# A change to a kernel

A Trainium2 kernel in raw Bass. Each change is traced through the code before it is run; then its result is given, and at the end why.

## The inputs

From the reference program:

~~~python
kernel_name = 'mk_conv_attn_hybrid_d4_conv_nchw512_r2_e3ce12'
~~~

The reference program's inputs, by name, type and shape:

~~~text
x: float32 [4, 256, 32, 32]
L0_conv_g_w: float32 [1, 256]
L0_conv_g_b: float32 [1]
L0_conv_theta_w: float32 [1, 256]
L0_conv_theta_b: float32 [1]
L0_conv_phi_w: float32 [1, 256]
L0_conv_phi_b: float32 [1]
L0_conv_w_w: float32 [256, 1]
L0_conv_w_b: float32 [256]
L0_conv_bn_gamma: float32 [256]
L0_conv_bn_beta: float32 [256]
L0_conv_bn_mean: float32 [256]
L0_conv_bn_var: float32 [256]
L0_conv_fc1_w: float32 [32, 256]
L0_conv_fc2_w: float32 [256, 32]
L1_conv_Wq: float32 [256, 256]
L1_conv_Wkv: float32 [512, 256]
L1_conv_Wo: float32 [256, 256]
L1_conv_bo: float32 [256]
L2_attn_ip_w: float32 [256, 256]
L2_attn_ip_b: float32 [256]
L2_attn_fw_ln_g: float32 [2, 256]
L2_attn_fw_ln_b: float32 [2, 256]
L2_attn_fw_slow_w: float32 [2, 776, 256]
L2_attn_fw_out_w: float32 [2, 256, 256]
L2_attn_ff_ln_g: float32 [256]
L2_attn_ff_ln_b: float32 [256]
L2_attn_ff_w1: float32 [1024, 256]
L2_attn_ff_b1: float32 [1024]
L2_attn_ff_w2: float32 [256, 1024]
L2_attn_ff_b2: float32 [256]
L2_ffn_input_patterns: float32 [1024, 256]
L2_ffn_process_input_weights: float32 [512, 1024]
L2_ffn_process_values: float32 [512, 128]
L2_ffn_output_input_weights: float32 [1024, 128]
L2_ffn_output_patterns: float32 [1024, 256]
L3_attn_w_qkv: float32 [256, 768]
L3_attn_conv_w: float32 [8, 8]
L3_attn_conv_b: float32 [8]
L3_attn_bn_gamma: float32 [8]
L3_attn_bn_beta: float32 [8]
L3_attn_w_out: float32 [256, 256]
L3_attn_b_out: float32 [256]
L3_ffn_w1: float32 [8, 256, 512]
L3_ffn_b1: float32 [8, 512]
L3_ffn_w2: float32 [8, 512, 256]
L3_ffn_b2: float32 [8, 256]
L3_ffn_wg: float32 [256, 8]
L3_ffn_bg: float32 [8]
~~~

## The kernel

This version passes the check below. Parts that the changes do not touch are left out, as marked.

~~~python
from contextlib import ExitStack
import concourse.bass as bass
from concourse import mybir
ALU = mybir.AluOpType
ACT = mybir.ActivationFunctionType
AX = mybir.AxisListType
F32 = mybir.dt.float32
P = 128
B, C, HW = 4, 256, 1024
T = B * HW
CH = C // P
GROUP = 512
NG = T // GROUP
TILE = 128
NT = T // TILE
HEADS, DH = 8, 32
# ... lines 17 to 22 left out
class Steps:
    def __init__(self, eng, sem):
        self.eng, self.sem, self.n = eng, sem, 0
    def clear(self):
        self.eng.sem_clear(self.sem)
        self.n = 0
    def mark(self, ins):
        ins.then_inc(self.sem, 1)
        self.n += 1
    def sync(self):
        self.eng.wait_ge(self.sem, self.n)
    def done(self, ins):
        ins.then_inc(self.sem, 1)
        self.n += 1
        self.eng.wait_ge(self.sem, self.n)
# ... lines 38 to 45 left out
        self.X = self.sb("X", [P, CH, T])
# ... lines 47 to 50 left out
        self.psum = ctx.enter_context(nc.psum_tensor("psum", [P, 8, 512], F32))
        self.bank = [self.psum[:, i, :] for i in range(8)]
    def sb(self, name, shape, ctx=None):
        return (ctx or self.ctx).enter_context(self.nc.sbuf_tensor(name, shape, F32))
# ... lines 55 to 58 left out
    def credit(eng, sem, n):
        eng.sem_inc(sem, n)
# ... lines 61 to 64 left out
    def const(self, name, lo=0, hi=P):
        return self.K[lo:hi, CONST[name], :]
# ... lines 67 to 86 left out
    nc, d, X = k.nc, k.d, k.X
# ... lines 88 to 90 left out
        sb = lambda n, s: k.sb(n, s, ctx)
# ... lines 92 to 107 left out
        st = sb("c_st", [P, CH, 2, 6])
# ... lines 109 to 119 left out
        s_w, s_map, s_th, s_pool, s_fc1, s_hid, s_fc2, s_exp, s_gst, s_gavg, s_gvar, s_gsd, s_pg, s_img = (
            k.sem("s_c_" + n) for n in "w map th pool fc1 hid fc2 exp gst gavg gvar gsd pg img".split())
        s_var, s_std, s_vps, s_vm, s_ops, s_om, s_dch = (
            k.sem("s_c_" + n) for n in "var std vps vm ops om dch".split())
        bank = k.bank
# ... lines 125 to 273 left out
def norm_stage(k, name, src, dst, gain=None, shift=None):
# ... lines 275 to 277 left out
        sq = k.sb(f"{name}_sq", [P, 2, CH, GROUP], ctx)
        var = k.sb(f"{name}_var", [P, 2, GROUP], ctx)
        rstd = k.sb(f"{name}_rstd", [P, 2, GROUP], ctx)
        s_mean, s_cen, s_sq, s_msq, s_var, s_std, s_dch = (
            k.sem(f"s_{name}_{n}") for n in "mean cen sq msq var std dch".split())
        bank = k.bank
# ... lines 284 to 345 left out
def dense_stage(k, name, w_dram, src, dst, bias=None, add=False):
# ... lines 347 to 349 left out
        s_w, s_mm, s_out = (k.sem(f"s_{name}_{n}") for n in "w mm out".split())
        bank = k.bank
# ... lines 352 to 384 left out
def ffn_stage(k, H, Y):
# ... lines 386 to 388 left out
    with ExitStack() as ctx:
# ... lines 390 to 393 left out
        s_w, s_up, s_relu, s_down, s_out = (k.sem(f"s_ff_{n}") for n in "w up relu down out".split())
        bank = k.bank
        with nc.Block() as block:
# ... lines 397 to 422 left out
            def _(act):
                act.wait_ge(s_w, 48)
                with act.Fori(0, NG // 2) as i:
                    for u in range(2):
                        for f in range(FT):
                            act.wait_ge(s_up, i * 2 * FT + u * FT + f + 1)
                            act.activation(hid[:, u, f, :], bank[f % 4][:, :], ACT.Relu,
                                           bias=b1[:, f:f + 1]).then_inc(s_relu, 1)
# ... lines 431 to 442 left out
def fast_weight_stage(k, layer, H):
# ... lines 444 to 446 left out
    QKN = 2 * C
    with ExitStack() as ctx:
        sb = lambda n, s: k.sb(f"{n_}_{n}", s, ctx)
# ... lines 450 to 465 left out
        keep = sb("keep", [P, NT])
# ... lines 467 to 472 left out
        bank = k.bank
# ... lines 474 to 477 left out
        rows = lambda c: slice(32 * c, 32 * c + 32)
        with nc.Block() as block:
# ... lines 480 to 488 left out
            def _(pe):
                def project(i):
                    pe.wait_ge(s_staged, i + 1)
                    for b, (lo, hi) in ((0, (0, QKN)), (3, (QKN, 3 * C + HEADS))):
                        for h in range(CH):
                            mm = pe.matmul(bank[b][:, 0:hi - lo], stage[:, h, :], w[:, h, lo:hi],
                                           start=(h == 0), stop=(h == CH - 1))
                    mm.then_inc(s_proj, 1)
                def turn(i, u):
                    pe.wait_ge(s_qk, i + 1)
                    for c in range(4):
                        pe.transpose(bank[2][:, P * c:P * c + P], qk[:, u, P * c:P * c + P], k.const("ident"))
                    for c in range(2):
                        mm = pe.transpose(bank[5][:, P * c:P * c + P], rhs[:, 1, P * c:P * c + P],
                                          k.const("ident"))
                    mm.then_inc(s_tr, 1)
# ... lines 505 to 528 left out
                def propagate(i, it):
                    for g in range(2):
# ... lines 531 to 535 left out
                        src = (rk if it else r0)[g]
# ... lines 537 to 638 left out
            def _(act):
                def exponentials(i):
                    act.wait_ge(s_dif, i + 1)
                    act.activation(ex[:, :], dif[:, :], ACT.Exp)
                    act.activation(eb[:, 0, :], bank[3][:, C:C + HEADS], ACT.Exp, scale=-1.0).then_inc(s_exp, 1)
                def turned(i, u):
                    act.wait_ge(s_tr, i + 1)
                    def split(per_head, src):
                        for j in range(HG):
                            last = act.activation(per_head[rows(j), :, j, :],
                                                  src[rows(j), :].rearrange("p (g t) -> p g t", g=2), ACT.Copy)
                        last.then_inc(s_trc, 1)
                    kt, bt, qt = bank[2][:, C:QKN], bank[5][:, 0:C], bank[2][:, 0:C]
# ... lines 652 to 683 left out
            def _(dve):
# ... lines 685 to 704 left out
                def masked(i, g):
                    dve.wait_ge(s_gram, i * 2 + g + 1)
                    L, Lt = (grid(bk(g)[:, :]) for bk in (BL, BT))
                    own.mark(dve.tensor_tensor(l8t[g][:, :, :], Lt, over("m8t"), ALU.mult))
                    own.mark(dve.tensor_tensor(l8[g][:, :, :], L, over("m8"), ALU.mult))
                    own.done(dve.tensor_tensor(loff[g][:, :, :], L, over("moff"), ALU.mult))
                    dve.tensor_tensor(z1[g][:, :, :], over("ident"), l8t[g][:, :, :],
                                      ALU.subtract).then_inc(s_l8, 1)
# ... lines 713 to 840 left out
def pattern_stage(k, H, unsure):
    nc, d = k.nc, k.d
    FAR = 2.0 ** 100
    N_IN, N_PROC, N_OUT, D_PV = 1024, 512, 1024, 128
    IN, PROC, OUT = (N_IN, 128, 4, 0), (N_PROC, 64, 4, 1), (N_OUT, 128, 5, 2)
    with ExitStack() as ctx:
        sb = lambda n, s: k.sb(f"pt_{n}", s, ctx)
# ... lines 848 to 869 left out
        bank, psum = k.bank, k.psum
        flat = lambda ap: ap.rearrange("p b n -> p (b n)")
        NR = NT // 4
        X, Y = 0, 2
# ... lines 874 to 877 left out
        with nc.Block() as block:
# ... lines 879 to 920 left out
            def _(pe):
# ... lines 922 to 929 left out
                def turn(v, u, job):
                    pe.wait_ge(s_k, job + 1)
                    pe.wait_ge(s_tc, job + 1)
                    for c in range(N_IN // P):
                        mm = pe.transpose(bank[2 + c // 4][:, P * (c % 4):P * (c % 4) + P],
                                          kept[:, v + u, P * c:P * c + P], k.const("ident"))
                    mm.then_inc(s_t, 1)
                    pe.wait_ge(s_tc, job + 2)
# ... lines 938 to 992 left out
            def _(act):
                def gelu(v, u, n, src, ready, at, sig):
                    act.wait_ge(ready, at)
                    act.activation(acts[:, v + u, 0:n], src, ACT.Gelu,
                                   accum_out=total[:, v + u:v + u + 1]).then_inc(sig, 1)
# ... lines 998 to 1006 left out
                def after_process(i, v, last):
                    for u in range(2):
                        act.wait_ge(s_top, 4 * i + v + u + 1)
                        act.activation(ex[:, u, :], acts[:, v + u, 0:N_PROC], ACT.Exp,
                                       bias=top[:, u:u + 1]).then_inc(s_ex, 1)
# ... lines 1012 to 1046 left out
            def _(dve):
# ... lines 1048 to 1052 left out
                def kth_largest(v, layer):
                    n, keep, counts, row = layer
# ... lines 1055 to 1095 left out
                    both(lambda u: dve.scalar_tensor_tensor(pick[:, u, :], num[:, 0, :], near[:, u, 0:1],
                                                            best[:, u, :], ALU.is_equal, ALU.mult,
                                                            accum_out=kth[:, u, 1:2]))
# ... lines 1099 to 1101 left out
                    both(lambda u: dve.scalar_tensor_tensor(eq7[:, u, :], num[:, 1, 0:7], near[:, u, 1:2],
                                                            eq7[:, u, :], ALU.is_equal, ALU.mult,
                                                            accum_out=sg[:, u, 4:5]))
# ... lines 1105 to 1114 left out
                def process(i, v):
                    for u in range(2):
                        dve.wait_ge(s_gp, 4 * i + v + u + 2)
                        dve.tensor_reduce(top[:, u:u + 1], acts[:, v + u, 0:N_PROC], AX.X, ALU.max,
                                          negate=True).then_inc(s_top, 1)
# ... lines 1120 to 1124 left out
                    both(lambda u: dve.scalar_tensor_tensor(side[:, u, 0:N_PROC], over[:, u, 0:N_PROC], 1.0,
                                                            ex[:, u, :], ALU.mult, ALU.mult,
                                                            accum_out=tot[:, u, 0:1]))
# ... lines 1128 to 1132 left out
                def round_(i, last=False):
# ... lines 1134 to 1144 left out
                    dve.wait_ge(s_k, 8 * i + (10 if not last else 8))
# ... lines 1146 to 1151 left out
                dve.wait_ge(s_k, 2)
# ... lines 1153 to 1159 left out
def unsure_stage(k, unsure, flag):
    nc = k.nc
    s_sum, s_flag = k.sem("s_us_sum"), k.sem("s_us_flag")
    with nc.Block() as block:
        @block.tensor
        def _(pe):
# ... lines 1166 to 1168 left out
            mm.then_inc(s_sum, 1)
        @block.vector
        def _(dve):
            dve.wait_ge(s_sum, 1)
# ... lines 1173 to 1175 left out
def search_stage(k, H):
    nc, d = k.nc, k.d
    TAKEN = -(2.0 ** 100)
    N_IN, N_PROC, N_OUT, D_PV = 1024, 512, 1024, 128
    K_IN, K_PROC, K_OUT = 128, 64, 128
    with ExitStack() as ctx:
        sb = lambda n, s: k.sb(f"ps_{n}", s, ctx)
# ... lines 1183 to 1191 left out
        ex = sb("ex", [P, N_PROC]); tot = sb("tot", [P, 2])
        agg = sb("agg", [P, TILE])
        (s_w, s_staged, s_a, s_g, s_k, s_t, s_tc, s_p, s_gp, s_top, s_ex, s_kp, s_tp, s_tpc, s_ag, s_agc,
         s_o, s_go, s_ko, s_to, s_toc, s_y, s_x, s_dch) = (k.sem(f"s_ps_{n}") for n in (
             "w staged a g k t tc p gp top ex kp tp tpc ag agc o go ko to toc y x dch").split())
        bank, psum = k.bank, k.psum
        with nc.Block() as block:
            @block.sync
            def _(sp):
                for to, n in ((w_in, "pt_in"), (w_proc, "pt_proc"), (w_val, "pt_val"), (w_out, "pt_out")):
                    sp.dma_start(to[:, :, :], d[n]).then_inc(s_w, 16)
                sp.dma_start(w_oi[:, :], d["pt_oi"]).then_inc(s_w, 16)
            @block.gpsimd
            def _(pool):
                with pool.Fori(0, NT) as i:
                    pool.wait_ge(s_a, i + 1)
                    pool.tensor_copy(stage[:, :, :], H[:, :, bass.ds(i * TILE, TILE)]).then_inc(s_staged, 1)
            @block.tensor
            def _(pe):
                pe.wait_ge(s_w, 80)
                k.credit(pe, s_a, 1)
                with pe.Fori(0, NT) as i:
# ... lines 1214 to 1219 left out
                    mm.then_inc(s_a, 1)
                    pe.wait_ge(s_k, i + 1)
# ... lines 1222 to 1224 left out
                    mm.then_inc(s_t, 1)
# ... lines 1226 to 1255 left out
            def _(act):
                flat = lambda ap: ap.rearrange("p b n -> p (b n)")
                k.credit(act, s_go, 1)
                with act.Fori(0, NT) as i:
                    act.wait_ge(s_a, i + 2)
                    act.activation(acts[:, :], flat(psum[:, 0:2, :]), ACT.Gelu).then_inc(s_g, 1)
                    act.wait_ge(s_t, i + 1)
                    act.activation(flat(keptT[:, :, :]), flat(psum[:, 2:4, :]), ACT.Copy).then_inc(s_tc, 1)
# ... lines 1264 to 1266 left out
                    act.activation(ex[:, :], acts[:, 0:N_PROC], ACT.Exp, bias=top[:, 0:1]).then_inc(s_ex, 1)
                    act.wait_ge(s_tp, i + 1)
                    act.activation(flat(keptT[:, 0:4, :]), bank[5], ACT.Copy).then_inc(s_tpc, 1)
                    act.wait_ge(s_ag, i + 1)
                    act.activation(agg[:, :], bank[6][:, 0:TILE], ACT.Copy).then_inc(s_agc, 1)
                    act.wait_ge(s_o, i + 1)
                    act.activation(acts[:, :], flat(psum[:, 0:2, :]), ACT.Gelu).then_inc(s_go, 1)
                    act.wait_ge(s_to, i + 1)
                    act.activation(flat(keptT[:, :, :]), flat(psum[:, 2:4, :]), ACT.Copy).then_inc(s_toc, 1)
            @block.vector
            def _(dve):
                own = Steps(dve, s_dch)
                def take(n, count, first=None):
                    own.done(dve.memset(best[:, :], 0.0))
                    for r in range(count // 8):
                        src = (left if r else acts)[:, 0:n]
# ... lines 1283 to 1286 left out
                with dve.Fori(0, NT) as i:
# ... lines 1288 to 1290 left out
                    dve.scalar_tensor_tensor(kept[:, :], left[:, :], TAKEN, acts[:, :], ALU.is_equal,
                                             ALU.mult).then_inc(s_k, 1)
# ... lines 1293 to 1295 left out
                    dve.wait_ge(s_ex, i + 1)
# ... lines 1297 to 1299 left out
                    dve.tensor_scalar(kept[:, 0:N_PROC], kept[:, 0:N_PROC], tot[:, 1:2], None,
                                      ALU.mult).then_inc(s_kp, 1)
                    dve.wait_ge(s_go, i + 2)
                    take(N_OUT, K_OUT)
                    dve.scalar_tensor_tensor(kept[:, :], left[:, :], TAKEN, acts[:, :], ALU.is_equal,
                                             ALU.mult).then_inc(s_ko, 1)
                    dve.wait_ge(s_y, i + 1)
                    dve.tensor_copy(H[:, :, bass.ds(i * TILE, TILE)],
                                    bank[7][:, 0:CH * TILE].rearrange("p (h t) -> p h t", h=CH)).then_inc(s_x, 1)
                dve.wait_ge(s_x, NT)
@stage
def head_mixing_stage(k, H):
    nc, d = k.nc, k.d
    QT_, QB = 16, 128
# ... lines 1314 to 1351 stand in the diff
                sp.dma_start(qmask[:, :, :], d["hm_qmask"]).then_inc(s_w, 16)
                sp.dma_start(cbcol[:, :], d["hm_cbcol"]).then_inc(s_w, 16)
# ... lines 1354 to 1439 stand in the diff
                                    g = 4 * o + j
# ... lines 1441 to 1559 stand in the diff
                cb = k.V[:, VEC["conv_b"], :]
                own.done(dve.tensor_scalar(st[:, 6, :], bank[1][:, 0:CH], 1.0 / (float(B) * HW * HW), None, ALU.mult))
                own.done(dve.tensor_tensor(st[:, 6, :], st[:, 6, :], cb, ALU.subtract))
                own.done(dve.scalar_tensor_tensor(st[:, 2, :], st[:, 1, :], -2.0, st[:, 6, :], ALU.mult, ALU.add))
                own.done(dve.tensor_tensor(st[:, 2, :], st[:, 2, :], st[:, 6, :], ALU.mult))
                own.done(dve.tensor_tensor(st[:, 2, :], st[:, 2, :], st[:, 0, :], ALU.add))
                dve.tensor_scalar(st[:, 3, :], st[:, 2, :], EPS, None, ALU.add).then_inc(s_var, 1)
                dve.wait_ge(s_sd, 1)
                own.done(dve.reciprocal(st[:, 5, :], st[:, 4, :]))
                own.done(dve.tensor_tensor(st[:, 5, :], st[:, 5, :], k.V[:, VEC["bn3_gamma"], :], ALU.mult))
                own.done(dve.scalar_tensor_tensor(st[:, 6, :], st[:, 6, :], -1.0, st[:, 5, :], ALU.mult, ALU.mult))
                own.done(dve.tensor_tensor(st[:, 6, :], st[:, 6, :], k.V[:, VEC["bn3_beta"], :], ALU.add))
                for h in range(CH):
                    own.done(dve.tensor_scalar(toff[:, h, :], vsum[:, :, h], st[:, 6, h:h + 1], None, ALU.mult))
# ... lines 1574 to 1579 left out
def expert_stage(k, H):
    nc, d, X = k.nc, k.d, k.X
    E, F = 8, 512
    FT = F // P
    with ExitStack() as ctx:
        sb = lambda n, s: k.sb(f"ex_{n}", s, ctx)
# ... lines 1586 to 1588 left out
        one = sb("one", [E, E, P])
# ... lines 1590 to 1595 left out
        (s_w, s_staged, s_lg, s_lgc, s_sub, s_exp, s_gate, s_gt, s_gtc, s_bc, s_up, s_relu, s_hid, s_down, s_out,
         s_dch) = (k.sem(f"s_ex_{n}") for n in names)
        bank = k.bank
        with nc.Block() as block:
            @block.sync
            def _(sp):
                for to, n in ((wg[:, :, :], "ex_wg"), (bg[:, :], "ex_bg"), (one[:, :, :], "ex_one"),
                              (b2[:, :], "ex_b2"), (b1[:, :, :], "ex_b1"), (w1[:, :, :, :], "ex_w1"),
                              (w2[:, :, :, :], "ex_w2")):
                    sp.dma_start(to, d[n]).then_inc(s_w, 16)
            @block.gpsimd
            def _(pool):
                with pool.Fori(0, NT) as i:
                    pool.wait_ge(s_lg, i + 1)
                    pool.tensor_copy(stage[:, :, :], H[:, :, bass.ds(i * TILE, TILE)]).then_inc(s_staged, 1)
# ... lines 1611 to 1661 left out
            def _(act):
# ... lines 1663 to 1665 left out
                act.activation(ge[:, :, :], cmp_[:, :, :], ACT.Exp).then_inc(s_exp, 1)
                for c in range(NT // 4):
                    act.wait_ge(s_gt, c + 1)
                    act.activation(gT[:, GROUP * c:GROUP * c + GROUP], bank[c % 4][0:E, :], ACT.Copy).then_inc(s_gtc, 1)
                with act.Fori(0, NG) as g:
                    for e in range(E):
                        for f in range(FT):
# ... lines 1673 to 1675 left out
                            act.activation(r[:, e % 2, f, :], bank[f], ACT.Relu,
                                           bias=b1[:, e, f:f + 1]).then_inc(s_relu, 1)
# ... lines 1678 to 1724 left out
def pattern_layer(k, H):
    with ExitStack() as ctx:
        unsure = k.sb("unsure", [P, 2], ctx)
        flag = ctx.enter_context(k.nc.sbuf_tensor("flag", [1, 1], mybir.dt.int32))
# ... lines 1729 to 1731 left out
        rows = k.nc.values_load(flag[:, :], min_val=0, max_val=2 ** 20)
# ... lines 1733 to 1738 left out
def store_stage(k, out, src=None):
    nc = k.nc
    s = k.sem("s_stored")
    src = k.X if src is None else src
    with nc.Block() as block:
        @block.sync
        def _(sp):
            for h in range(CH):
                sp.dma_start(out[:, P * h:P * h + P, :].rearrange("b p n -> p b n"),
                             src[:, h, :].rearrange("p (b n) -> p b n", b=B)).then_inc(s, 16)
            sp.wait_ge(s, 16 * CH)
def program(nc, d, out):
    with ExitStack() as ctx:
# ... lines 1752 to 1754 left out
        H = k.sb("H", [P, CH, T])
# ... lines 1756 to 1779 left out
    return np.ascontiguousarray(np.stack([m[n].astype(np.float32) for n in CONST], 1))
def layout(inputs):
# ... lines 1782 to 1784 left out
    rows = lambda w: w.reshape(w.shape[0] // P, P, w.shape[1]).transpose(1, 0, 2)
# ... lines 1786 to 1812 left out
        out[f"slow{n}"] = rows(np.concatenate(cols, 0).T)
        out[f"fo{n}"] = rows(a["L2_attn_fw_out_w"][n].T)
    out["ff_w1"] = rows(a["L2_attn_ff_w1"].T)
    out["ff_w2"] = rows(a["L2_attn_ff_w2"].T)
    start = np.zeros((3, 2, 6), np.float32)
    for row, (n, slope) in enumerate(((1024, 2.884), (512, 2.884), (1024, 3.3))):
        width = 400 / (0.3989 * 0.206 * n)
        start[row, 0] = np.array([slope, 0, slope - width, 0, slope + width, 0]) / n
        start[row, 1] = [0, 0, 0, 400, 0, -400]
    out["pt_start"] = np.repeat(start[None], P, 0)
    num = np.stack([np.arange(8), np.arange(1, 9), np.array([1, -1, 0, 0, 0, 0, 0, 0])])
    out["pt_num"] = np.repeat(num[None].astype(np.float32), P, 0)
    out["pt_in"] = rows(a["L2_ffn_input_patterns"].T)
    out["pt_proc"] = rows(a["L2_ffn_process_input_weights"].T)
# ... lines 1827 to 1836 stand in the diff
    out["hm_out"] = rows(a["L3_attn_w_out"])
    out["ex_w1"] = a["L3_ffn_w1"].reshape(8, CH, P, 512).transpose(2, 0, 1, 3)
    out["ex_w2"] = a["L3_ffn_w2"].reshape(8, 4, P, C).transpose(2, 0, 1, 3)
    out["ex_b1"] = a["L3_ffn_b1"].reshape(8, 4, P).transpose(2, 0, 1)
    out["ex_b2"] = a["L3_ffn_b2"]
    out["ex_wg"] = rows(a["L3_ffn_wg"])
    out["ex_bg"] = np.repeat(a["L3_ffn_bg"][None], P, 0)
    out["ex_one"] = np.repeat(np.eye(8, dtype=np.float32)[:, :, None], P, 2)
    out["ff_b1"] = a["L2_attn_ff_b1"].reshape(-1, P).T
    return {n: np.ascontiguousarray(w) for n, w in out.items()}
def kernel(**inputs):
    import concourse.bacc as bacc
    from concourse.bass_utils import run_bass_kernel_spmd
# ... lines 1850 to 1858 left out
~~~

## The check

Each version is built for the chip and then run in the instruction-level simulator with its race detector on. The run must end, and the outputs must be finite and agree with the reference within bounds. A version can fail by a data race, a semaphore race, a deadlock, NaN or inf, wrong values, a read of memory that it has not written, or a refusal by the build. The simulator fills memory that was never written with NaN and refuses most reads of bytes that still belong to an earlier tile.

## Change 1, to the kernel above

~~~diff
--- before.py
+++ after.py
@@ -1314,38 +1314,44 @@
     NQ = QB // QT_
     NB = HW // QB
     MT = HW // P
+    NPAIR = HEADS // 2
+    TI = NB * NQ
     SCALE = float(DH) ** -0.5
     with ExitStack() as ctx:
         sb = lambda n, s: k.sb(f"hm_{n}", s, ctx)
-        w = sb("w", [P, CH, 3 * C])
+        w = sb("w", [P, CH, 2 * C])
+        wq = sb("wq", [P, CH, NPAIR, P])
         wcol = sb("wcol", [P, HEADS])
         wrow = sb("wrow", [P, CH, HEADS])
-        qmask = sb("qmask", [P, 4, QT_])
+        qmask = sb("qmask", [P, 2, QT_])
         kron = sb("kron", [P, HEADS, QT_])
         hb = sb("hb", [P, CH, HW])
-        q = sb("q", [P, CH, HW]); kt = sb("kt", [P, CH, HW]); v = sb("v", [P, MT, C])
-        qd = sb("qd", [P, 2, CH, 4, QT_])
+        q = sb("q", [P, NPAIR, HW]); kt = sb("kt", [P, NPAIR, 512]); v = sb("v", [P, MT, C])
+        qd = sb("qd", [P, 2, NPAIR, 2, QT_])
         ex = sb("ex", [P, 2, HW])
         nm = sb("nm", [P, 2]); rsum = sb("rsum", [P, 2]); rinv = sb("rinv", [P, 2])
         mix = sb("mix", [P, 2, HEADS * QT_])
+        Aq = sb("Aq", [P, 2, HW])
         A = sb("A", [P, MT, HEADS, QB])
         junk = sb("junk", [P, HW])
-        ssq = sb("ssq", [P, NQ]); ssum = sb("ssum", [P, NQ])
+        ssq = sb("ssq", [P, B * TI]); ssum = sb("ssum", [P, 1])
         cbcol = sb("cbcol", [P, 1])
         lane = sb("lane", [P, CH, P])
         sums = sb("sums", [P, 1])
         plus = sb("plus", [P, HW])
         vsum = sb("vsum", [P, B, CH])
         st = sb("st", [P, 8, CH]); toff = sb("toff", [P, CH, B])
-        names = "w kron hb proj qkv vproj vc vs vsc qd s nm ex mix a ac pv pvc ssq ssqd tot var sd dch pch ach img aq sum".split()
-        (s_w, s_kron, s_hb, s_proj, s_qkv, s_vproj, s_vc, s_vs, s_vsc, s_qd, s_s, s_nm, s_ex, s_mix, s_a, s_ac,
-         s_pv, s_pvc, s_ssq, s_ssqd, s_tot, s_var, s_sd, s_dch, s_pch, s_ach, s_img, s_aq, s_sum) = (
+        names = ("w kron hb q q_ev k k_ev v v_ev vs vs_ev qd s nm ex rinv mix aq cp sq run t ac pv pv_ev "
+                 "tot var sd dch pch").split()
+        (s_w, s_kron, s_hb, s_q, s_q_ev, s_k, s_k_ev, s_v, s_v_ev, s_vs, s_vs_ev, s_qd, s_s, s_nm, s_ex, s_rinv,
+         s_mix, s_aq, s_cp, s_sq, s_run, s_t, s_ac, s_pv, s_pv_ev, s_tot, s_var, s_sd, s_dch, s_pch) = (
              k.sem(f"s_hm_{n}") for n in names)
         bank, psum = k.bank, k.psum
         flat2 = lambda ap: ap.rearrange("p b n -> p (b n)")
         with nc.Block() as block:
             @block.sync
             def _(sp):
+                sp.dma_start(wq[:, :, :, :], d["hm_wq"]).then_inc(s_w, 16)
                 sp.dma_start(w[:, :, :], d["hm_w"]).then_inc(s_w, 16)
                 sp.dma_start(wcol[:, :], d["hm_wcol"]).then_inc(s_w, 16)
                 sp.dma_start(wrow[:, :, :], d["hm_wrow"]).then_inc(s_w, 16)
@@ -1354,86 +1360,94 @@
                 sp.dma_start(lane[:, :, :], d["hm_lane"]).then_inc(s_w, 16)
             @block.gpsimd
             def _(pool):
-                pool.wait_ge(s_w, 96)
+                def masked(b, i, u):
+                    pool.wait_ge(s_s, b * TI + i + 1)
+                    src = q[:, :, bass.ds(i * QT_, QT_)].unsqueeze(2).broadcast_to([P, NPAIR, 2, QT_])
+                    pool.tensor_tensor(qd[:, u, :, :, :], src,
+                                       qmask[:, :, :].unsqueeze(1).broadcast_to([P, NPAIR, 2, QT_]),
+                                       ALU.mult).then_inc(s_qd, 1)
+                def weights(b, i, u):
+                    pool.wait_ge(s_rinv, b * TI + i + 1)
+                    pool.tensor_scalar(mix[:, u, :], kron[:, :, :].rearrange("p g n -> p (g n)"),
+                                       rinv[:, u:u + 1], None, ALU.mult).then_inc(s_mix, 1)
+                pool.wait_ge(s_w, 112)
+                pool.wait_ge(s_kron, 1)
+                k.credit(pool, s_s, 2)
                 with pool.Fori(0, B) as b:
-                    pool.wait_ge(s_vproj, b * 2 + 1)
+                    pool.wait_ge(s_v, b + 1)
                     pool.tensor_copy(hb[:, :, :], H[:, :, bass.ds(b * HW, HW)]).then_inc(s_hb, 1)
-                    with pool.Fori(0, NB) as n:
-                        pool.wait_ge(s_qkv, b * 4 + 4)
-                        for t in range(NQ):
-                            i = (b * NB + n) * NQ + t
-                            pool.wait_ge(s_s, i + 1)
-                            for h in range(CH):
-                                src = q[:, h, bass.ds(n * QB + t * QT_, QT_)].unsqueeze(1).broadcast_to([P, 4, QT_])
-                                last = pool.tensor_tensor(qd[:, t % 2, h, :, :], src, qmask[:, :, :], ALU.mult)
-                                if h == 0:
-                                    last.then_inc(s_pch, 1)
-                            last.then_inc(s_qd, 1)
+                    pool.wait_ge(s_q_ev, b * 8 + 8)
+                    masked(b, 0, 0)
+                    masked(b, 1, 1)
+                    with pool.Fori(0, TI // 2 - 1) as j:
+                        for u in range(2):
+                            weights(b, j * 2 + u, u)
+                            masked(b, j * 2 + u + 2, u)
+                    for u in range(2):
+                        weights(b, TI - 2 + u, u)
             @block.tensor
             def _(pe):
-                pe.wait_ge(s_w, 96)
-                k.credit(pe, s_vproj, 1)
-                k.credit(pe, s_s, 2)
+                pe.wait_ge(s_w, 112)
+                k.credit(pe, s_v, 1)
+                k.credit(pe, s_pv_ev, 2)
+                k.credit(pe, s_cp, 1)
                 with pe.Fori(0, B) as b:
-                    pe.wait_ge(s_hb, b + 1)
-                    pe.wait_ge(s_pvc, b * NB * 2 + 1)
-                    for m in range(2):
-                        for o in range(CH):
+                    def project():
+                        pe.wait_ge(s_hb, b + 1)
+                        pe.wait_ge(s_pv_ev, b * NB * 2 + 2)
+                        for pr in range(NPAIR):
                             for n in range(2):
                                 for h in range(CH):
-                                    mm = pe.matmul(bank[4 * m + 2 * o + n], w[:, h, C * m + P * o:C * m + P * o + P],
+                                    mm = pe.matmul(bank[2 * pr + n], wq[:, h, pr, :], hb[:, h, 512 * n:512 * n + 512],
+                                                   start=(h == 0), stop=(h == CH - 1))
+                                mm.then_inc(s_q, 1)
+                        for pr in range(NPAIR):
+                            pe.wait_ge(s_q_ev, b * 8 + pr + 1)
+                            for n in range(2):
+                                for h in range(CH):
+                                    mm = pe.matmul(bank[pr][64 * n:64 * n + 64, :], w[:, h, 64 * pr:64 * pr + 64],
                                                    hb[:, h, 512 * n:512 * n + 512], start=(h == 0), stop=(h == CH - 1))
-                                mm.then_inc(s_proj, 1)
-                    for m in range(MT):
-                        if m == 0:
-                            pe.wait_ge(s_qkv, b * 4 + 4)
-                        if m == 4:
-                            pe.wait_ge(s_ach, b * 4 + 4)
+                            mm.then_inc(s_k, 1)
+                        pe.wait_ge(s_q_ev, b * 8 + 8)
+                        for m in range(MT):
+                            for h in range(CH):
+                                mm = pe.matmul(bank[4 + m // 2][:, C * (m % 2):C * (m % 2) + C],
+                                               hb[:, h, P * m:P * m + P], w[:, h, C:2 * C],
+                                               start=(h == 0), stop=(h == CH - 1))
+                        mm.then_inc(s_v, 1)
+                    def value_sums():
+                        pe.wait_ge(s_v_ev, b * 2 + 2)
                         for h in range(CH):
-                            mm = pe.matmul(bank[m][:, 0:C], hb[:, h, P * m:P * m + P],
-                                           w[:, h, 2 * C:3 * C], start=(h == 0), stop=(h == CH - 1))
-                        if m % 4 == 3:
-                            mm.then_inc(s_vproj, 1)
-                    pe.wait_ge(s_vc, b * 2 + 2)
-                    for h in range(CH):
-                        for m in range(MT):
-                            mm = pe.matmul(bank[6][:, h:h + 1], v[:, m, P * h:P * h + P], k.const("one")[:, 0:1],
-                                           start=(m == 0), stop=(m == MT - 1))
-                    mm.then_inc(s_vs, 1)
-                    pe.wait_ge(s_vsc, b + 1)
-                    def scores(blk, t):
-                        pe.wait_ge(s_qd, blk * NQ + t + 1)
+                            for m in range(MT):
+                                mm = pe.matmul(bank[4][:, h:h + 1], v[:, m, P * h:P * h + P], k.const("one")[:, 0:1],
+                                               start=(m == 0), stop=(m == MT - 1))
+                        mm.then_inc(s_vs, 1)
+                        pe.wait_ge(s_vs_ev, b + 1)
+                    def scores(i, u):
+                        pe.wait_ge(s_qd, b * TI + i + 1)
+                        for pr in range(NPAIR):
+                            for c in range(2):
+                                mm = pe.matmul(bank[2 * u + c][32 * pr:32 * pr + 32, :],
+                                               qd[64 * c:64 * c + 64, u, pr, :, :].rearrange("p j n -> p (j n)"),
+                                               kt[64 * c:64 * c + 64, pr, :], start=True, stop=True)
+                        mm.then_inc(s_s, 1)
+                    def mixed(i, u):
+                        pe.wait_ge(s_mix, b * TI + i + 1)
+                        pe.wait_ge(s_cp, b * TI + i + 1)
                         for c in range(2):
-                            for a in range(CH):
-                                mm = pe.matmul(bank[2 * (t % 2) + c][64 * a:64 * a + 64, :],
-                                               qd[:, t % 2, a, :, :].rearrange("p j n -> p (j n)"),
-                                               kt[:, a, 512 * c:512 * c + 512], start=True, stop=True)
-                        mm.then_inc(s_s, 1)
-                    def mixed(blk, t):
-                        pe.wait_ge(s_mix, blk * NQ + t + 1)
-                        if t:
-                            pe.wait_ge(s_ac, blk * NQ + t)
-                        for m in range(MT):
-                            mm = pe.matmul(bank[4 + m // 4][:, P * (m % 4):P * (m % 4) + P],
-                                           ex[:, t % 2, P * m:P * m + P], mix[:, t % 2, :], start=True, stop=True)
-                        mm.then_inc(s_a, 1)
-                        pe.wait_ge(s_sum, blk * NQ + t + 1)
-                        pe.wait_ge(s_ssq, blk * NQ + t + 1)
-                        if t == 0:
-                            pe.wait_ge(s_pvc, blk * 2 + 1)
-                        for c in range(2):
-                            mm = pe.matmul(bank[6 + c], mix[:, t % 2, :], ex[:, t % 2, 512 * c:512 * c + 512],
+                            mm = pe.matmul(bank[4 + c], mix[:, u, :], ex[:, u, 512 * c:512 * c + 512],
                                            start=True, stop=True)
                         mm.then_inc(s_aq, 1)
-                    def block_of_queries(n, last):
-                        blk = b * NB + n
-                        for t in range(NQ):
-                            mixed(blk, t)
-                            if not (last and t >= NQ - 2):
-                                scores(blk, t + 2)
-                        pe.wait_ge(s_ac, blk * NQ + NQ)
-                        pe.wait_ge(s_sum, blk * NQ + NQ + 1)
-                        pe.wait_ge(s_ssq, blk * NQ + NQ + 1)
+                    def turn(i, u, free=True):
+                        pe.wait_ge(s_cp, b * TI + i + 2)
+                        if free:
+                            pe.wait_ge(s_ac, b * TI + i)
+                        for m in range(MT):
+                            mm = pe.transpose(bank[6 + m // 4][:, P * (m % 4):P * (m % 4) + P],
+                                              Aq[:, u, P * m:P * m + P], k.const("ident"))
+                        mm.then_inc(s_t, 1)
+                    def values(n):
+                        pe.wait_ge(s_ac, b * TI + n * NQ + NQ)
                         for m in range(MT):
                             for o in range(CH):
                                 for j in range(4):
@@ -1441,119 +1455,157 @@
                                     mm = pe.matmul(bank[6 + o][32 * j:32 * j + 32, 0:QB], v[:, m, DH * g:DH * g + DH],
                                                    A[:, m, g, :], start=(m == 0), stop=(m == MT - 1))
                         mm.then_inc(s_pv, 1)
-                    scores(b * NB, 0)
-                    scores(b * NB, 1)
-                    with pe.Fori(0, NB - 1) as n:
-                        block_of_queries(n, False)
-                    block_of_queries(NB - 1, True)
-                pe.wait_ge(s_ssqd, B * NB + 1)
-                pe.wait_ge(s_pvc, B * NB * 2 + 1)
+                    def block_of_queries(n, first, last):
+                        for t in range(NQ):
+                            i = n * NQ + t
+                            mixed(i, t % 2)
+                            if t == 0 and not first:
+                                turn(i - 1, 1)
+                            if t == 1 and not first:
+                                values(n - 1)
+                            if t > 1:
+                                turn(i - 1, (t - 1) % 2)
+                            if not (last and t >= NQ - 2):
+                                pe.wait_ge(s_ex, b * TI + i + 1)
+                                scores(i + 2, t % 2)
+                            if t == 1:
+                                if not first:
+                                    pe.wait_ge(s_pv_ev, b * NB * 2 + n * 2 + 2)
+                                turn(i - 1, 0, free=not first)
+                    project()
+                    pe.wait_ge(s_k_ev, b * 4 + 4)
+                    scores(0, 0)
+                    scores(1, 1)
+                    value_sums()
+                    block_of_queries(0, True, False)
+                    with pe.Fori(1, NB - 1) as n:
+                        block_of_queries(n, False, False)
+                    block_of_queries(NB - 1, False, True)
+                    turn(TI - 1, 1)
+                    values(NB - 1)
+                pe.wait_ge(s_run, B * TI + 1)
+                pe.wait_ge(s_dch, 1)
                 for h in range(CH):
-                    pe.matmul(bank[0][:, NQ * h:NQ * h + NQ], lane[:, h, :], ssum[:, :], start=True, stop=True)
+                    pe.matmul(bank[0][:, h:h + 1], lane[:, h, :], ssum[:, :], start=True, stop=True)
                     mm = pe.matmul(bank[1][:, h:h + 1], lane[:, h, :], sums[:, :], start=True, stop=True)
                 mm.then_inc(s_tot, 1)
             @block.scalar
             def _(act):
                 k.load_table(act, ACT.Exp)
-                k.credit(act, s_ssq, 1)
                 with act.Fori(0, B) as b:
-                    for j in range(2):
-                        for n in range(2):
-                            act.wait_ge(s_proj, b * 8 + 4 + 2 * j + n + 1)
-                            act.activation(kt[:, j, 512 * n:512 * n + 512], bank[4 + 2 * j + n],
-                                           ACT.Copy).then_inc(s_ach, 1)
-                    act.wait_ge(s_ach, b * 4 + 4)
-                    def exponentials(blk, t):
-                        act.wait_ge(s_nm, blk * NQ + t + 1)
-                        act.activation(ex[:, t % 2, :], flat2(psum[:, 2 * (t % 2):2 * (t % 2) + 2, :]), ACT.Exp,
-                                       bias=nm[:, t % 2:t % 2 + 1],
-                                       accum_out=rsum[:, t % 2:t % 2 + 1]).then_inc(s_ex, 1)
-                    def block_of_queries(n, last):
-                        blk = b * NB + n
-                        for t in range(NQ):
-                            if not (last and t == NQ - 1):
-                                exponentials(blk, t + 1)
-                            if t == 0:
-                                act.wait_ge(s_ssqd, blk + 1)
-                            act.wait_ge(s_sum, blk * NQ + t + 2)
-                            act.activation(junk[:, :], flat2(psum[:, 6:8, :]), ACT.Square,
-                                           accum_out=ssq[:, t:t + 1]).then_inc(s_ssq, 1)
-                            act.wait_ge(s_ssq, blk * NQ + t + 2)
-                    exponentials(b * NB, 0)
-                    with act.Fori(0, NB - 1) as n:
-                        block_of_queries(n, False)
-                    block_of_queries(NB - 1, True)
+                    def exponentials(i, u):
+                        act.wait_ge(s_nm, b * TI + i + 1)
+                        act.activation(ex[:, u, :], flat2(psum[:, 2 * u:2 * u + 2, :]), ACT.Exp,
+                                       bias=nm[:, u:u + 1], accum_out=rsum[:, u:u + 1]).then_inc(s_ex, 1)
+                    def squares(i, u):
+                        act.wait_ge(s_cp, b * TI + i + 2)
+                        act.activation(junk[:, :], Aq[:, u, :], ACT.Square,
+                                       accum_out=ssq[:, bass.ds(b * TI + i, 1)]).then_inc(s_sq, 1)
+                    def keep(i, u, fresh=False):
+                        act.wait_ge(s_aq, b * TI + i + 1)
+                        if not fresh:
+                            act.wait_ge(s_t, b * TI + i - 1)
+                            act.wait_ge(s_run, b * TI + i)
+                            act.wait_ge(s_sq, b * TI + i - 1)
+                        act.activation(Aq[:, u, :], flat2(psum[:, 4:6, :]), ACT.Copy).then_inc(s_cp, 1)
+                    for pr in range(NPAIR):
+                        act.wait_ge(s_q, b * 8 + 2 * pr + 2)
+                        act.activation(q[:, pr, 512:HW], bank[2 * pr + 1], ACT.Copy, scale=SCALE).then_inc(s_q_ev, 1)
+                    for pr in range(NPAIR):
+                        act.wait_ge(s_k, b * 4 + pr + 1)
+                        act.activation(kt[:, pr, :], bank[pr], ACT.Copy).then_inc(s_k_ev, 1)
+                    exponentials(0, 0)
+                    exponentials(1, 1)
+                    keep(0, 0, fresh=True)
+                    squares(0, 0)
+                    act.wait_ge(s_aq, b * TI + 1)
+                    exponentials(2, 0)
+                    keep(1, 1, fresh=True)
+                    with act.Fori(1, TI // 2 - 1) as j:
+                        for u in range(2):
+                            i = j * 2 + u
+                            squares(i - 1, 1 - u)
+                            act.wait_ge(s_aq, b * TI + i)
+                            exponentials(i + 1, 1 - u)
+                            keep(i, u)
+                    squares(TI - 3, 1)
+                    act.wait_ge(s_aq, b * TI + TI - 2)
+                    exponentials(TI - 1, 1)
+                    keep(TI - 2, 0)
+                    squares(TI - 2, 0)
+                    keep(TI - 1, 1)
+                    squares(TI - 1, 1)
                 act.wait_ge(s_var, 1)
                 act.activation(st[:, 4, :], st[:, 3, :], ACT.Sqrt).then_inc(s_sd, 1)
             @block.vector
             def _(dve):
-                own = Steps(dve, s_dch)
-                k.credit(dve, s_pvc, 1)
-                k.credit(dve, s_ssqd, 1)
-                dve.wait_ge(s_w, 96)
+                own = Steps(dve, s_pch)
+                dve.wait_ge(s_w, 112)
                 dve.tensor_tensor(kron[:, :, :], k.const("mkron").rearrange("p (g n) -> p g n", g=HEADS),
                                   wcol[:, :].unsqueeze(2).broadcast_to([P, HEADS, QT_]), ALU.mult).then_inc(s_kron, 1)
-                dve.wait_ge(s_kron, 1)
-                own.done(dve.memset(ssum[:, :], 0.0))
-                dve.memset(sums[:, :], 0.0).then_inc(s_sum, 1)
+                dve.memset(sums[:, :], 0.0).then_inc(s_run, 1)
+                dve.wait_ge(s_run, 1)
                 with dve.Fori(0, B) as b:
-                    own.clear()
-                    for o in range(CH):
-                        for n in range(2):
-                            dve.wait_ge(s_proj, b * 8 + 2 * o + n + 1)
-                            dve.tensor_scalar(q[:, o, 512 * n:512 * n + 512], bank[2 * o + n], SCALE, None,
-                                              ALU.mult).then_inc(s_qkv, 1)
+                    def maxima(i, u):
+                        dve.wait_ge(s_s, b * TI + i + 3)
+                        dve.tensor_reduce(nm[:, u:u + 1], flat2(psum[:, 2 * u:2 * u + 2, :]),
+                                          AX.X, ALU.max, negate=True).then_inc(s_nm, 1)
+                    def inverse(i, u):
+                        dve.wait_ge(s_ex, b * TI + i + 1)
+                        dve.reciprocal(rinv[:, u:u + 1], rsum[:, u:u + 1]).then_inc(s_rinv, 1)
+                    def running(i, u):
+                        dve.wait_ge(s_cp, b * TI + i + 2)
+                        dve.wait_ge(s_run, b * TI + i + 1)
+                        dve.tensor_scalar(plus[:, :], Aq[:, u, :], cbcol[:, :], sums[:, :],
+                                          ALU.add, ALU.add, accum_out=sums[:, :]).then_inc(s_run, 1)
+                    def evacuate(i, t):
+                        dve.wait_ge(s_t, b * TI + i + 1)
+                        dve.tensor_copy(A[:, :, :, QT_ * t:QT_ * t + QT_],
+                                        flat2(psum[:, 6:8, :]).rearrange("p (m g n) -> p m g n", m=MT, g=HEADS)
+                                        ).then_inc(s_ac, 1)
+                    def outputs(n):
+                        dve.wait_ge(s_pv, b * NB + n + 1)
+                        for o in range(CH):
+                            dve.tensor_copy(H[:, o, bass.ds(b * HW + n * QB, QB)],
+                                            bank[6 + o][:, 0:QB]).then_inc(s_pv_ev, 1)
+                    def block_of_queries(n, first, last):
+                        for t in range(NQ):
+                            i = n * NQ + t
+                            more = not (last and t == NQ - 1)
+                            if more:
+                                maxima(i + 1, (t + 1) % 2)
+                            if not (first and t == 0):
+                                running(i - 1, (t - 1) % 2)
+                            if more:
+                                inverse(i + 1, (t + 1) % 2)
+                            if t == 1 and not first:
+                                outputs(n - 1)
+                            if not (first and t == 0):
+                                evacuate(i - 1, (t - 1) % NQ)
+                    for pr in range(NPAIR):
+                        dve.wait_ge(s_q, b * 8 + 2 * pr + 1)
+                        dve.tensor_scalar(q[:, pr, 0:512], bank[2 * pr], SCALE, None, ALU.mult).then_inc(s_q_ev, 1)
+                    dve.wait_ge(s_v, b + 2)
                     for m in range(2):
-                        dve.wait_ge(s_vproj, b * 2 + m + 2)
-                        dve.tensor_copy(v[:, 4 * m:4 * m + 4, :], psum[:, 4 * m:4 * m + 4, 0:C]).then_inc(s_vc, 1)
+                        dve.tensor_copy(v[:, 4 * m:4 * m + 4, :],
+                                        psum[:, 4 + 2 * m:6 + 2 * m, :].rearrange("p b (m c) -> p (b m) c", c=C)
+                                        ).then_inc(s_v_ev, 1)
+                    maxima(0, 0)
                     dve.wait_ge(s_vs, b + 1)
                     dve.tensor_copy(vsum[:, bass.ds(b, 1), :].rearrange("p b h -> p (b h)"),
-                                    bank[6][:, 0:CH]).then_inc(s_vsc, 1)
-                    def maxima(blk, t):
-                        dve.wait_ge(s_s, blk * NQ + t + 3)
-                        dve.tensor_reduce(nm[:, t % 2:t % 2 + 1], flat2(psum[:, 2 * (t % 2):2 * (t % 2) + 2, :]),
-                                          AX.X, ALU.max, negate=True).then_inc(s_nm, 1)
-                    def weights(blk, t):
-                        dve.wait_ge(s_ex, blk * NQ + t + 1)
-                        own.done(dve.reciprocal(rinv[:, t % 2:t % 2 + 1], rsum[:, t % 2:t % 2 + 1]))
-                        dve.tensor_scalar(mix[:, t % 2, :], kron[:, :, :].rearrange("p g n -> p (g n)"),
-                                          rinv[:, t % 2:t % 2 + 1], None, ALU.mult).then_inc(s_mix, 1)
-                    def block_of_queries(n, last):
-                        blk = b * NB + n
-                        own.clear()
-                        def evacuate(t):
-                            dve.wait_ge(s_a, blk * NQ + t + 1)
-                            dve.tensor_copy(A[:, :, :, QT_ * t:QT_ * t + QT_],
-                                            flat2(psum[:, 4:6, :]).rearrange("p (m g n) -> p m g n", m=MT, g=HEADS)
-                                            ).then_inc(s_ac, 1)
-                        def running(t):
-                            dve.wait_ge(s_aq, blk * NQ + t + 1)
-                            dve.wait_ge(s_sum, blk * NQ + t + 1)
-                            dve.tensor_scalar(plus[:, :], flat2(psum[:, 6:8, :]), cbcol[:, :], sums[:, :],
-                                              ALU.add, ALU.add, accum_out=sums[:, :]).then_inc(s_sum, 1)
-                        for t in range(NQ):
-                            if not (last and t == NQ - 1):
-                                maxima(blk, t + 1)
-                            evacuate(t)
-                            if not (last and t == NQ - 1):
-                                weights(blk, t + 1)
-                            running(t)
-                        dve.wait_ge(s_pv, blk + 1)
-                        for o in range(CH):
-                            dve.tensor_copy(H[:, o, bass.ds(b * HW + n * QB, QB)],
-                                            bank[6 + o][:, 0:QB]).then_inc(s_pvc, 1)
-                        dve.wait_ge(s_ssq, blk * NQ + NQ + 1)
-                        dve.tensor_tensor(ssum[:, :], ssum[:, :], ssq[:, :], ALU.add).then_inc(s_ssqd, 1)
-                        dve.wait_ge(s_ssqd, blk + 2)
-                    maxima(b * NB, 0)
-                    weights(b * NB, 0)
-                    with dve.Fori(0, NB - 1) as n:
-                        block_of_queries(n, False)
-                    block_of_queries(NB - 1, True)
-                own.clear()
+                                    bank[4][:, 0:CH]).then_inc(s_vs_ev, 1)
+                    inverse(0, 0)
+                    block_of_queries(0, True, False)
+                    with dve.Fori(1, NB - 1) as n:
+                        block_of_queries(n, False, False)
+                    block_of_queries(NB - 1, False, True)
+                    running(TI - 1, 1)
+                    evacuate(TI - 1, NQ - 1)
+                    outputs(NB - 1)
+                dve.wait_ge(s_sq, B * TI)
+                dve.tensor_reduce(ssum[:, :], ssq[:, :], AX.X, ALU.add).then_inc(s_dch, 1)
                 dve.wait_ge(s_tot, 1)
-                own.done(dve.tensor_reduce(st[:, 0, :], bank[0][:, 0:CH * NQ].rearrange("p (h n) -> p h n", h=CH),
-                                           AX.X, ALU.add))
+                own.done(dve.tensor_copy(st[:, 0, :], bank[0][:, 0:CH]))
                 own.done(dve.tensor_reduce(st[:, 1, :], wrow[:, :, :], AX.X, ALU.add))
                 own.done(dve.tensor_scalar(st[:, 0, :], st[:, 0, :], 1.0 / (float(B) * HW * HW), None, ALU.mult))
                 own.done(dve.tensor_scalar(st[:, 1, :], st[:, 1, :], 1.0 / HW, None, ALU.mult))
@@ -1827,10 +1879,11 @@
     out["pt_val"] = rows(a["L2_ffn_process_values"])
     out["pt_oi"] = a["L2_ffn_output_input_weights"].T
     out["pt_out"] = rows(a["L2_ffn_output_patterns"])
-    out["hm_w"] = rows(a["L3_attn_w_qkv"])
+    out["hm_w"] = rows(a["L3_attn_w_qkv"][:, C:])
+    out["hm_wq"] = np.repeat(rows(a["L3_attn_w_qkv"][:, :C]).reshape(P, CH, 4, 1, 64), 2, 3).reshape(P, CH, 4, P)
     out["hm_wcol"] = np.repeat(a["L3_attn_conv_w"].T, P // HEADS, 0)
     out["hm_wrow"] = np.repeat(a["L3_attn_conv_w"], DH, 0).reshape(CH, P, HEADS).transpose(1, 0, 2)
-    out["hm_qmask"] = np.repeat((np.arange(P)[:, None, None] // DH == np.arange(4)[None, :, None]), 16, 2).astype(np.float32)
+    out["hm_qmask"] = np.repeat((np.arange(P)[:, None, None] % 64 // DH == np.arange(2)[None, :, None]), 16, 2).astype(np.float32)
     out["hm_cbcol"] = np.repeat(a["L3_attn_conv_b"], P // HEADS)[:, None]
     mine = np.arange(P)[:, None, None] // 16 == np.arange(CH)[None, :, None] * 4 + np.arange(P)[None, None, :] // DH
     out["hm_lane"] = mine.astype(np.float32)
~~~

### Trace

1. Hunks in order.
- Allocation: `w` becomes [P,2,512]; `wq`, `Aq` are new; `q` is [P,4,1024], `kt` [P,4,512], `qd` [P,2,4,2,16], `ssq` [P,256], `ssum` [P,1]. The semaphore list is rewritten.
- Sync: one more DMA, `hm_wq`.
- Pool: `masked` and `weights` (which builds `mix`), with the credit of `s_s` moved here.
- PE: `project` (Q in banks 0-7, K in 0-3, V in 4-7), `value_sums` (bank 4), `scores` (0-3), `mixed` (4-5), `turn` (6-7), `values` (6-7).
- ACT: evacuates odd Q banks and K; runs `exponentials`, `keep`, `squares`.
- DVE: evacuates even Q banks and V; runs `maxima`, `inverse`, `running`, `evacuate`, `outputs`, and one final reduction.
- Layout: `hm_w` keeps K and V columns, `hm_wq` repeats each 64-column pair, `hm_qmask` is modulo 64.

2. Constants and space. NQ = 8, NB = 8, TI = 64, NPAIR = 4. Seven DMAs give 112, which every `s_w` wait names. The name list and the tuple both have 30 entries. Growth is about 19 KB. The printed shapes, with X and H at 32,768 bytes each, come to about 177 KB of roughly 208 KiB. `K` and `V` are left out, so the total is not exact, but about 36 KB remains for them.

3. Layout. `kt[64n+d, pr, :]` holds key half n of pair pr. `wq` gives q twice, in partitions 0-63 and 64-127. Scores contract `qd[64c:64c+64]` with `kt[64c:64c+64]` into `bank[2u+c][32pr:32pr+32]`. Row 32pr+16j+n is head-major, matching `kron`. The two row tiles write different banks, so the Trainium skill's warning on row tiles in one bank is kept. The pool operands are [P,4,2,16] on both sides and lie in SBUF.

4. Q evacuation. PE does `mm.then_inc(s_q, 1)` for banks 0 to 7 in order. DVE waits `b * 8 + 2 * pr + 1`, reads `bank[2 * pr]` and increments `s_q_ev`. ACT waits `b * 8 + 2 * pr + 2`, reads `bank[2 * pr + 1]` and increments the same `s_q_ev`. Batch 0 thus has four increments from each of two engines.

5. What does PE wait for before K? It executes `pe.wait_ge(s_q_ev, b * 8 + pr + 1)` and then writes `bank[pr]`. For pr = 0, b = 0 the value is 1. Bank 0 is read by DVE, but ACT's evacuation of bank 1 also raises the count to 1. Nothing orders ACT's first copy behind DVE's: one waits for `s_q` 1, the other for 2, and neither waits for the other. By the time PE reaches this wait its eight Q groups have been issued, so all eight evacuations may be in progress.

6. Can a later threshold close it? For pr = 1 the wait is 2 and bank 1 belongs to ACT; DVE copies of banks 0 and 2 alone reach 2. For pr = 3 the wait is 4; DVE's four copies reach it with bank 3 unread. Only the value 8 is unambiguous, as used by `masked` and before V. The thresholds are right only if the engines strictly alternate, and no line makes them. Likely timing does alternate, since a PE group separates the copies, but that is a rate and not an order. Removed code used `s_qkv` from DVE and `s_ach` from ACT separately. The four partial waits are therefore open to different increments, and bank 0 may be overwritten under DVE's read on some schedule.

7. Do other semaphores have two sources? `s_s`: pool credits 2 before `masked`; PE's increments need `s_qd`, so they follow the credit. `s_cp`: PE credits 1, and ACT's first `keep` waits for `s_aq`, issued later by PE. `s_pv_ev`: PE credits 2 before any `s_pv`. `s_v` comes from PE alone. These are ordered.

8. Double buffers. `masked(i)` waits `s_s` i+1 = 2 + (scores up to i-2), so `qd[u]` is free. `scores(i+2)` waits `s_ex` i+1, so its banks are read. `exponentials(2)` waits `s_aq` 1, releasing `ex[0]`. `keep(i)` waits `s_t` i-1, `s_run` i and `s_sq` i-1, covering turn, running and squares of i-2. At i = 2 these are 1, 2, 1. At i = 63 they are 62, 63, 62.

9. Does `keep(0, 0, fresh=True)` in batch 1 overwrite `Aq[0]` too early? It waits `s_aq` 65. PE reached that after `project` waited `s_pv_ev` 18, which needs the last `outputs`, behind `running(63)` on DVE. DVE is strict FIFO. ACT's own `squares(63)` precedes its Q copy, whose increment is in the full 8 that PE awaits before `scores`. Closed.

10. `junk` in consecutive `squares`: squares(i) waits `s_cp` for keep(i), issued on ACT after squares(i-1), and ACT is strict FIFO. The old explicit wait is replaced by that.

11. Banks 6-7 and progress. Block 1, t = 0: mixed(8), turn(7) with `s_ac` 7, scores(10). At t = 1: mixed(9), values(0) with `s_ac` 8 from evacuate(7), scores(11), then `s_pv_ev` 4 from `outputs(0)`, then turn(8). DVE runs evacuate(7), maxima(10), running(8), inverse(10), outputs(0), evacuate(8), so `A` slot 0 is rewritten after values(0). The last block issues scores up to 63, and the tail performs turn(63), values(7). No cycle is found.

12. Ending. `s_run` reaches 1 + 256 = 257 and `s_sq` 256, both as awaited. The 256 `ssq` columns are each written once before the reduction. `own` now counts on `s_pch` outside loops only. `st[:, 0, :]` takes one sum per channel column.

13. Weighing. Counts, values, space and progress hold. The fault is `s_q_ev`: partial waits 1 to 4 on a semaphore raised by two unordered engines, met on PE in the first batch before the first K matmul. The data overlap in bank 0 depends on the schedule and comes only behind that wait, whereas the ambiguity of the wait exists on every schedule. The forecast is a semaphore race, with a PSUM data race as the other way the same fault could be reported.

Verdict before the run: it fails with a semaphore race (chance of passing: 13 in 100).

### Result

The version failed with a semaphore race.

~~~text
SemaphoreRace: PE (I-9508) waits for semaphore $104 s_hm_q_ev >= 1, which can be met by DVE (I-10699) (incremented it to 1) and also by DVE (I-10699) (incremented it to 1), DVE (I-10703) (incremented it to 3): on hardware the wait may pass after either.
~~~

## Trying a fix

Steps 5, 6 and 13 found this: PE's `s_q_ev >= 1` guards bank 0, yet DVE and ACT both raise `s_hm_q_ev`. DVE's I-10703 is counted to 3, so ACT's increments share that count. Each evacuating engine needs its own semaphore, which keeps the early K projection.

~~~diff
--- before.py
+++ after.py
@@ -1342,7 +1342,7 @@
         vsum = sb("vsum", [P, B, CH])
         st = sb("st", [P, 8, CH]); toff = sb("toff", [P, CH, B])
-        names = ("w kron hb q q_ev k k_ev v v_ev vs vs_ev qd s nm ex rinv mix aq cp sq run t ac pv pv_ev "
+        names = ("w kron hb q q_ev q_act k k_ev v v_ev vs vs_ev qd s nm ex rinv mix aq cp sq run t ac pv pv_ev "
                  "tot var sd dch pch").split()
-        (s_w, s_kron, s_hb, s_q, s_q_ev, s_k, s_k_ev, s_v, s_v_ev, s_vs, s_vs_ev, s_qd, s_s, s_nm, s_ex, s_rinv,
+        (s_w, s_kron, s_hb, s_q, s_q_ev, s_q_act, s_k, s_k_ev, s_v, s_v_ev, s_vs, s_vs_ev, s_qd, s_s, s_nm, s_ex, s_rinv,
          s_mix, s_aq, s_cp, s_sq, s_run, s_t, s_ac, s_pv, s_pv_ev, s_tot, s_var, s_sd, s_dch, s_pch) = (
              k.sem(f"s_hm_{n}") for n in names)
@@ -1377,5 +1377,6 @@
                     pool.wait_ge(s_v, b + 1)
                     pool.tensor_copy(hb[:, :, :], H[:, :, bass.ds(b * HW, HW)]).then_inc(s_hb, 1)
-                    pool.wait_ge(s_q_ev, b * 8 + 8)
+                    pool.wait_ge(s_q_ev, b * 4 + 4)
+                    pool.wait_ge(s_q_act, b * 4 + 4)
                     masked(b, 0, 0)
                     masked(b, 1, 1)
@@ -1403,5 +1404,5 @@
                                 mm.then_inc(s_q, 1)
                         for pr in range(NPAIR):
-                            pe.wait_ge(s_q_ev, b * 8 + pr + 1)
+                            pe.wait_ge((s_q_ev, s_q_act)[pr % 2], b * 4 + pr // 2 + 1)
                             for n in range(2):
                                 for h in range(CH):
@@ -1409,5 +1410,6 @@
                                                    hb[:, h, 512 * n:512 * n + 512], start=(h == 0), stop=(h == CH - 1))
                             mm.then_inc(s_k, 1)
-                        pe.wait_ge(s_q_ev, b * 8 + 8)
+                        pe.wait_ge(s_q_ev, b * 4 + 4)
+                        pe.wait_ge(s_q_act, b * 4 + 4)
                         for m in range(MT):
                             for h in range(CH):
@@ -1511,5 +1513,5 @@
                     for pr in range(NPAIR):
                         act.wait_ge(s_q, b * 8 + 2 * pr + 2)
-                        act.activation(q[:, pr, 512:HW], bank[2 * pr + 1], ACT.Copy, scale=SCALE).then_inc(s_q_ev, 1)
+                        act.activation(q[:, pr, 512:HW], bank[2 * pr + 1], ACT.Copy, scale=SCALE).then_inc(s_q_act, 1)
                     for pr in range(NPAIR):
                         act.wait_ge(s_k, b * 4 + pr + 1)
~~~

Banks 0 and 2 now wait for DVE counts 1 and 2, banks 1 and 3 for ACT counts 1 and 2, so each K write follows the reader of its own bank. Pool and PE wait for both fours before going on, which keeps batches apart. The risks are one more semaphore, 31 names in the stage, and a later fault hidden by this stop. The remaining waits recount cleanly, so passing is likely. Chance of passing: 80 in 100.

The patched version passed the check.

The pass confirms that with `s_q_act` split off, the race on `s_q_ev` is gone and no later fault shows in the simulator; the patched version was not run on a chip. The patch cures the fault: each K write follows the copy that empties its own bank. The early K projection and the shared evacuation stay. It costs one semaphore and one more wait on Pool and on PE in each batch. The message names two DVE increments and no ACT one, and it does not say which copy I-10703 is, so its count of 3 alone does not show that ACT shares the count, as the fix inferred. That comes from the printed `.then_inc(s_q_ev, 1)` on both engines, and the patched run, in which DVE alone raises `s_q_ev`, bears it out.

## Why change 1 failed

The rule, from the code and the message: where each copy adds 1, a partial count on a semaphore that two engines raise, with no order between their increments and none that puts the uncounted ones after the wait, does not tell exactly which copies have finished; only the full count does. Before the change the Q copies raised `s_qkv` from DVE alone and the K copies `s_ach` from ACT alone.

A chip is exposed too: PE could write bank 0 while DVE reads it, which the Trainium skill's PSUM page says raises `PSUM_COLLISION` and returns wrong data. This was not run on a chip.

The trace in hindsight. Steps 4 to 6 decided it, and step 13 weighed the fault correctly as a semaphore race. Recounted: 30 names before the patch, growth of 19,268 bytes, `s_pv_ev` 18 in batch 1, `s_run` 257, and `keep` thresholds 1, 2, 1 and 62, 63, 62 all hold. Step 2's total omits `K` and `V`, whose shapes are not printed, but the patched version builds with the same tiles. Step 6's remark on likely alternation was a guess about timing and carried no verdict. The bank 0 overlap it described was not reported separately by the check.

To carry over. When a change shares evacuation of PSUM banks between two engines and each copy adds 1 to their counter, check each partial wait on it: an increment that the wait did not count races unless it is ordered after the wait or after the increments that the wait counted. Where one races, give each engine its own semaphore and recompute the thresholds per bank, or order the engines, or wait for the full total.
